# A change to a kernel

A Trainium2 kernel in raw Bass. Each change is traced through the code before it is run; then its result is given, and at the end why.

## The inputs

From the reference program:

~~~python
kernel_name = 'mk_decoder_postln_d1_seqx_r4_ea8e71'
~~~

The reference program's inputs, by name, type and shape:

~~~text
x: float32 [32, 256, 256]
ctx_1024: float32 [32, 256, 256]
mask_Bx1x1xS2_ik0: int32 [32, 1, 1, 256]
L0_attn_wq: float32 [256, 256]
L0_attn_wk: float32 [256, 256]
L0_attn_wv: float32 [256, 256]
L0_xattn_Wq: float32 [256, 256]
L0_xattn_bq: float32 [256]
L0_xattn_Wk: float32 [256, 256]
L0_xattn_bk: float32 [256]
L0_xattn_Wv: float32 [256, 256]
L0_xattn_bv: float32 [256]
L0_xattn_Wo: float32 [256, 256]
L0_xattn_bo: float32 [256]
L0_ffn_router_w: float32 [256, 8]
L0_ffn_router_b: float32 [8]
L0_ffn_w1: float32 [8, 256, 1024]
L0_ffn_b1: float32 [8, 1024]
L0_ffn_w2: float32 [8, 1024, 256]
L0_ffn_b2: float32 [8, 256]
~~~

## The kernel

This version passes the check below. Parts that the changes do not touch are left out, as marked.

~~~python
from contextlib import ExitStack
import numpy as np
import concourse.bass as bass
from concourse import mybir
F32 = mybir.dt.float32
BF16 = mybir.dt.bfloat16
U32 = mybir.dt.uint32
I32 = mybir.dt.int32
ALU = mybir.AluOpType
ACT = mybir.ActivationFunctionType
AX = mybir.AxisListType
P = 128
D = 256
H = 16
R = D // H
S = 256
T2 = S // P
KD = D // P
SLOTS = 6
DATA = SLOTS * R
MASKED = DATA + 3
STACK = MASKED + 3
# ... lines 23 to 25 left out
SELF, CROSS = 0, 1
Q, K = 0, 1
PART_SLOTS = {Q: [(0, 2, 4), (1, 3), (5,)], K: [(0, 3, 5), (1, 2), (4,)]}
def bf16_parts(value):
    parts, rest = [], np.float32(value)
    for _ in range(3):
        part = (np.float32(rest).reshape(1).view(np.uint32) & np.uint32(0xFFFF0000)).view(np.float32)[0]
        parts.append(float(part))
        rest = np.float32(rest - part)
# ... lines 35 to 38 left out
        self.sem, self.per = sem, per
    def count(self, b, k=None):
        return b * self.per + (self.per if k is None else k)
    def due(self, b, k=None):
        value = self.count(b, k)
        return not isinstance(value, int) or value > 0
# ... lines 45 to 50 left out
def attention(nc, x_rows, x_cols, ctx_cols, mask_cols, w_self, w_cross, biases, tables, router, x2_out,
              slots, logits, NB):
    ctx = ExitStack()
    with ctx:
        def sb(name, shape, dt=F32):
            return ctx.enter_context(nc.sbuf_tensor(name, shape, dt))
# ... lines 57 to 60 left out
        wqk = [sb(f"wqk{t}", [P, KD, 2 * D]) for t in (SELF, CROSS)]
# ... lines 62 to 65 left out
        bias_qk = sb("bias_qk", [P, 2 * D])
# ... lines 67 to 70 left out
        ident = sb("ident", [P, P])
# ... lines 72 to 77 left out
        src = [sb("xT", [P, KD, S]), sb("ctxT", [P, KD, S])]
        x_res = sb("x_res", [P, T2, D])
        qk = [sb(f"qk{t}", [P, T2, 2 * D]) for t in (SELF, CROSS)]
        rot = sb("rot", [P, T2, 2 * D])
        rest = sb("rest", [P, T2, 2 * D])
        rest2 = sb("rest2", [P, T2, 2 * D])
        parts = [sb(f"parts{t}", [P, T2, 2, H, STACK], BF16) for t in (SELF, CROSS)]
        stack = [sb(f"stack{t}", [P, 2, H, S], BF16) for t in (SELF, CROSS)]
# ... lines 86 to 91 left out
        nrows = sb("nrows", [3 * H, S], BF16)
        prob = sb("prob", [P, 4, 2 * S])
        outT = [sb(f"outT{t}", [P, 4, S]) for t in (SELF, CROSS)]
# ... lines 95 to 97 left out
        stats = sb("stats", [P, T2, 6])
        mv = [sb(f"mv{t}", [P, T2, 2]) for t in (SELF, CROSS)]
        rstd = [sb(f"rstd{t}", [P, T2]) for t in (SELF, CROSS)]
        veps = [sb(f"veps{t}", [P, T2]) for t in (SELF, CROSS)]
        minus_half = sb("minus_half", [P, T2])
        x1 = sb("x1", [P, T2, D])
        x1b = sb("x1b", [P, T2, D])
        x1T = sb("x1T", [P, KD, S])
        att2 = sb("att2", [P, T2, D])
        attT = sb("attT", [P, KD, S])
        y2 = sb("y2", [P, T2, D])
        stats2 = sb("stats2", [P, T2, 6])
        x2 = sb("x2", [P, T2, D])
        x2T = sb("x2T", [P, KD, S])
        zero = sb("zero", [P, 8 * D])
# ... lines 113 to 121 stand in the diff
        max_in = both("max_in", 48)
        x2_sent = steps("x2_sent", 16)
        consts = steps("consts", 8)
        masks = steps("masks", 6)
        zeroed = steps("zeroed", 1)
        slots_zero = ctx.enter_context(nc.semaphore("slots_zero"))
        v_mm = both("v_mm", 1)
        v_ev = both("v_ev", 1)
        qk_mm = both("qk_mm", 2)
        qk_ev = both("qk_ev", 6, 2)
        split_p = both("split_p", 6, 9)
        split_a = both("split_a", 6)
        split_v = both("split_v", 10)
        tr_mm = both("tr_mm", 8)
        tr_evq = both("tr_evq", 4)
        tr_evk = both("tr_evk", 4)
# ... lines 138 to 141 left out
        neg_ev = both("neg_ev", 1)
# ... lines 143 to 147 left out
        ln = both("ln", 12, 11)
        ln_r = both("ln_r", 2)
        col_mm = both("col_mm", 1)
        col_ev = both("col_ev", 1)
# ... lines 152 to 154 left out
        x2T_ev = steps("x2T_ev", 1)
        r_mm = steps("r_mm", 1)
        r_ev = steps("r_ev", 1)
        fences = {e: ctx.enter_context(nc.semaphore("fence_" + e)) for e in ("pool", "pe", "dve")}
        def slots_of(emit, eng, loop_first=3):
# ... lines 160 to 163 left out
            first = min(loop_first, NB + 2)
            for i in range(first):
                step(i)
            if first <= last_full:
                with eng.Fori(first, last_full + 1) as i:
                    step(i)
                first = last_full + 1
            for i in range(first, NB + 2):
                step(i)
        def there(b):
            return not isinstance(b, int) or 0 <= b < NB
        def before(T, b):
            other = b - 2 if T == SELF else b + 1
            return min(other, NB - 1) if isinstance(other, int) else other
        def by_head(a, t):
            return a[:, t, :].rearrange("p (c h r) -> p c h r", c=2, h=H)
        def put_parts(copy, Y, t, part, n, level):
            more = [x for x in PART_SLOTS[part][n] if n == 2 or x != n]
# ... lines 182 to 191 stand in the diff
            if isinstance(b, int) and b == 0:
                a = cols[0:1]
            else:
                a = cols[bass.ds(b, 1)]
            sp.dma_start(src[T][:, :, :], a.rearrange("b (k p) s -> p (b k) s", p=P)).then_inc(src_in[T].sem, 16)
        def load_res(sp, b):
            a = x_rows[0:1] if isinstance(b, int) and b == 0 else x_rows[bass.ds(b, 1)]
            sp.dma_start(x_res[:, :, :], a.rearrange("b (t p) d -> p (b t) d", p=P)).then_inc(res_in.sem, 16)
        @block.sync
        def _(sp):
            loads = [
                (wqk[SELF][:, :, :], w_self["qk"].rearrange("(k p) n -> p k n", p=P)),
# ... lines 204 to 233 left out
            def emit(i, X, Y, bX, bY):
# ... lines 235 to 249 left out
                if there(bX):
                    sp.wait_ge(neg_ev[X].sem, neg_ev[X].count(bX))
                    if max_in[X].due(bX - 1):
                        sp.wait_ge(max_in[X].sem, max_in[X].count(bX - 1))
                    for j in range(3):
                        sp.dma_start(stack[X][MASKED + j:MASKED + j + 1, Q, :, :],
                                     nrows[j * H:(j + 1) * H, :]).then_inc(max_in[X].sem, 16)
            slots_of(emit, sp)
            sp.wait_ge(x2_sent.sem, x2_sent.count(NB - 1))
            sp.wait_ge(slots_zero, slots.shape[0] // (8 * P) * 16)
        @block.tensor
        def _(pe):
# ... lines 262 to 312 stand in the diff
                if h % 4 == 0:
                    pe.wait_ge(tr_evq[X].sem, tr_evq[X].count(b, h // 4 + 1))
                    pe.wait_ge(tr_evk[X].sem, tr_evk[X].count(b, h // 4 + 1))
                if h >= 2:
                    pe.wait_ge(s_max[X].sem, s_max[X].count(b, h - 1))
                elif h == 0:
                    if s_max[1 - X].due(before(X, b)):
                        pe.wait_ge(s_max[1 - X].sem, s_max[1 - X].count(before(X, b)))
                    if s_max[X].due(b - 1):
                        pe.wait_ge(s_max[X].sem, s_max[X].count(b - 1))
                for t in range(T2):
                    mm = nc.tensor.matmul(ps_s[:, h % 2, t, :], stack[X][0:MASKED, Q, h, t * P:(t + 1) * P],
                                          stack[X][0:MASKED, K, h, :], start=True, stop=True)
                mm.then_inc(s_mm[X].sem, 1)
            def shifted(Y, b, h):
# ... lines 328 to 336 left out
                for t in range(T2):
                    mm = nc.tensor.matmul(ps_e[:, h % 2, t, :], stack[Y][0:STACK, K, h, t * P:(t + 1) * P],
                                          stack[Y][0:STACK, Q, h, :], start=True, stop=True)
                mm.then_inc(e_mm[Y].sem, 1)
            def with_values(Y, b, h):
                pe.wait_ge(e_exp[Y].sem, e_exp[Y].count(b, h + 1))
                if h == 0:
                    pe.wait_ge(v_ev[Y].sem, v_ev[Y].count(b))
                    if pv_ev[1 - Y].due(before(Y, b)):
                        pe.wait_ge(pv_ev[1 - Y].sem, pv_ev[1 - Y].count(before(Y, b)))
                    if pv_ev[Y].due(b - 1):
                        pe.wait_ge(pv_ev[Y].sem, pv_ev[Y].count(b - 1))
                elif h % 4 == 0:
                    pe.wait_ge(pv_ev[Y].sem, pv_ev[Y].count(b, h // 4))
                q = h % 4 * 32
                for t in range(T2):
                    mm = nc.tensor.matmul(ps_o[q:q + 32, 0:S], val[Y][:, t, h, :],
                                          prob[:, h % 4, t * S:(t + 1) * S], start=(t == 0), stop=(t == T2 - 1))
# ... lines 355 to 408 stand in the diff
                    if there(bY) and 4 <= n < H + 4:
# ... lines 410 to 434 stand in the diff
                make_stack(SELF, 0, g)
            slots_of(emit, pe)
        @block.scalar
        def _(act):
            def stack_q(Y, b, g):
                act.wait_ge(tr_mm[Y].sem, tr_mm[Y].count(b, 2 * g + 1))
# ... lines 441 to 458 stand in the diff
                    act.wait_ge(pv_mm[Y].sem, pv_mm[Y].count(b, h - 3))
                elif h == 0:
                    if pv_mm[1 - Y].due(before(Y, b)):
                        act.wait_ge(pv_mm[1 - Y].sem, pv_mm[1 - Y].count(before(Y, b)))
# ... lines 463 to 466 left out
            def out_columns(Y, b, g):
# ... lines 468 to 471 left out
                nc.scalar.copy(outT[Y][:, g, :], ps_o[:, 0:S]).then_inc(pv_ev[Y].sem, 1)
            def columns(X, b):
                act.wait_ge(col_mm[X].sem, col_mm[X].count(b))
                if X == SELF:
                    if qk_mm[CROSS].due(b - 1):
                        act.wait_ge(qk_mm[CROSS].sem, qk_mm[CROSS].count(b - 1))
                else:
# ... lines 479 to 505 stand in the diff
            slots_of(emit, act)
        @block.vector
        def _(dve):
            nc.vector.memset(zero[:, :], 0.0).then_inc(zeroed.sem, 1)
            for T in (SELF, CROSS):
                nc.vector.memset(val[T][:, :, :, :], 1.0).then_inc(consts.sem, 1)
                nc.vector.memset(parts[T][:, :, :, :, :], 0.0).then_inc(consts.sem, 1)
                dve.wait_ge(consts.sem, consts.count(0, 3 * T + 2))
                for t in range(T2):
                    nc.vector.memset(parts[T][:, t, Q, :, DATA:MASKED], 1.0)
                    last = nc.vector.memset(parts[T][:, t, K, :, MASKED:STACK], 1.0)
# ... lines 517 to 526 left out
            for j, part in enumerate(bf16_parts(MASK_VALUE)):
                nc.vector.tensor_scalar(mask_all[:, :, :, 1 + j], by_tile, part, None, ALU.mult).then_inc(masks.sem, 1)
            dve.wait_ge(consts.sem, consts.count(0))
            def maxima(X, b, h):
                dve.wait_ge(s_mm[X].sem, s_mm[X].count(b, h + 1))
                if h == 0:
                    if neg[X].due(b - 1):
                        dve.wait_ge(neg[X].sem, neg[X].count(b - 1))
                    if neg[1 - X].due(before(X, b)):
                        dve.wait_ge(neg[1 - X].sem, neg[1 - X].count(before(X, b)))
                nc.vector.tensor_reduce(smax[:, :, h], ps_s[:, h % 2, :, :], AX.X, ALU.max).then_inc(s_max[X].sem, 1)
            def values(X, b):
# ... lines 539 to 545 stand in the diff
                    bias = bias_v[:, :].rearrange("p (h r) -> p h r", h=H).unsqueeze(1).to_broadcast([P, T2, H, R])
                    nc.vector.tensor_tensor(val[X][:, :, :, 0:R], rows, bias, ALU.add).then_inc(v_ev[X].sem, 1)
            def queries_keys(Y, b, t):
                dve.wait_ge(qk_mm[Y].sem, qk_mm[Y].count(b, t + 1))
                if split_p[Y].due(b - 1):
# ... lines 551 to 564 stand in the diff
                  .then_inc(qk_ev[Y].sem, 1)
                nc.vector.tensor_tensor(turned[:, :, 1, :], pairs[:, :, 0, :], sin, ALU.mult).then_inc(qk_ev[Y].sem, 1)
# ... lines 567 to 599 stand in the diff
                                            ALU.subtract, ALU.mult).then_inc(s.sem, 1)
# ... lines 601 to 607 stand in the diff
                    if s.due(b - 1):
                        dve.wait_ge(s.sem, s.count(b - 1))
                    if ln[1 - X].due(before(X, b)):
                        dve.wait_ge(ln[1 - X].sem, ln[1 - X].count(before(X, b)))
                nc.vector.reciprocal(rden[:, t, :], heads[:, :, R]).then_inc(s.sem, 1)
                dve.wait_ge(s.sem, s.count(b, 2 * t + 1))
                nc.vector.tensor_tensor(dst[:, t, :].rearrange("p (h r) -> p h r", h=H), heads[:, :, 0:R],
                                        rden[:, t, :].unsqueeze(2).to_broadcast([P, H, R]), ALU.mult)\
                  .then_inc(s.sem, 1)
            def first_norm(b):
                dve.wait_ge(res_in.sem, res_in.count(b))
# ... lines 619 to 670 stand in the diff
            slots_of(emit, dve)
        @block.gpsimd
# ... lines 673 to 679 stand in the diff
                if Y == CROSS:
                    ready()
                    nc.gpsimd.tensor_copy(mask_now[:, :, :], mask_all[:, bass.ds(b, 1), :, :]
                                          .rearrange("p b t m -> p (b t) m")).then_inc(split_p[Y].sem, 1)
                    pool.wait_ge(split_p[Y].sem, split_p[Y].count(b, tally.one()))
                    ready()
                    for t in range(T2):
                        nc.gpsimd.tensor_copy(parts[Y][:, t, K, :, DATA:MASKED],
                                              mask_now[:, t, 1:4].unsqueeze(1).to_broadcast([P, H, 3]))\
                          .then_inc(split_p[Y].sem, 1)
                        tally.one()
                for t in range(T2):
                    pool.wait_ge(qk_ev[Y].sem, qk_ev[Y].count(b, (t + 1) * qk_ev[Y].per // T2))
                    ready()
                    if Y == SELF:
                        nc.gpsimd.tensor_tensor(qk[Y][:, t, :], qk[Y][:, t, :], rot[:, t, :], ALU.add)\
                          .then_inc(split_p[Y].sem, 1)
                    else:
                        nc.gpsimd.tensor_scalar(qk[Y][:, t, D:2 * D], qk[Y][:, t, D:2 * D], mask_now[:, t, 0:1],
                                                None, ALU.mult).then_inc(split_p[Y].sem, 1)
                    tally.one()
                if split_v[1 - Y].due(before(Y, b)):
# ... lines 702 to 707 stand in the diff
                        ready()
                        nc.gpsimd.tensor_tensor(by_head(left, t), by_head(level, t),
                                                parts[Y][:, t, :, :, n * R:(n + 1) * R], ALU.subtract)\
                          .then_inc(split_p[Y].sem, 1)
                        tally.one()
                assert tally.n == split_p[Y].per
            def negated_maxima(X, b):
# ... lines 715 to 726 left out
                level = nmax
                for j in range(3):
# ... lines 729 to 731 left out
                    if j < 2:
# ... lines 733 to 737 left out
                        level = new
            def inverse_deviation(X, b):
                pool.wait_ge(ln[X].sem, ln[X].count(b, 10 if X == SELF else 9))
                ready()
                nc.gpsimd.tensor_scalar(veps[X][:, :], mv[X][:, :, 1], EPS, None, ALU.add).then_inc(ln_r[X].sem, 1)
                pool.wait_ge(ln_r[X].sem, ln_r[X].count(b, 1))
                ready()
                nc.gpsimd.tensor_tensor(rstd[X][:, :], veps[X][:, :], minus_half[:, :], ALU.pow).then_inc(ln_r[X].sem, 1)
            def residual_with_bias(b):
                pool.wait_ge(ln[SELF].sem, ln[SELF].count(b))
                if ln[CROSS].due(b - 1, 5):
                    pool.wait_ge(ln[CROSS].sem, ln[CROSS].count(b - 1, 5))
                ready()
# ... lines 751 to 775 stand in the diff
TOP = 2
TILES = 32 * T2
CAP = -(-32 * S * 5 // (E * 4))
ROWS = E * CAP
SKIP = 4 * ROWS
CT = 5
CHUNK = CT * P
CHUNKS = ROWS // CHUNK
HALF = CHUNK // 2
FT = F // P
GT = 4
GROUPS = TILES // GT
CHOSEN = 6 + 5 + 1 + 5 + 4
def routing(nc, logits, tables, slot_s, slot_g, weight):
    ctx = ExitStack()
    with ctx:
        def sb(name, shape, dt=F32):
            return ctx.enter_context(nc.sbuf_tensor(name, shape, dt))
        def sem(name):
            return ctx.enter_context(nc.semaphore(name))
# ... lines 796 to 803 left out
        left = sb("left", [P, TILES, E])
# ... lines 805 to 811 left out
        work = sb("work", [P, TILES, E])
# ... lines 813 to 817 left out
        loaded, step, exp_done, counted = sem("r_loaded"), sem("r_step"), sem("r_exp"), sem("r_counted")
# ... lines 819 to 924 left out
        self.sems, self.per = sems, per
    def count(self, q, parity):
        return q * (self.per // 2) + (self.per - parity * (self.per // 2))
    def due(self, q):
        return not isinstance(q, int) or q >= 0
def dispatch(nc, x2_dram, slots, slot_s):
    with ExitStack() as ctx:
        rows = ctx.enter_context(nc.sbuf_tensor("d_rows", [P, 2, GT, D], F32))
        index = ctx.enter_context(nc.sbuf_tensor("d_index", [P, 2, TOP, GT], U32))
        def sem(name):
            return ctx.enter_context(nc.semaphore(name))
# ... lines 936 to 970 left out
def experts(nc, slots, results, ident_dram, w1, b1, w2, b2):
    per_expert = CAP // CHUNK
    with ExitStack() as ctx:
        def sb(name, shape, dt=F32):
            return ctx.enter_context(nc.sbuf_tensor(name, shape, dt))
        def sem(name):
            return ctx.enter_context(nc.semaphore(name))
        ident = sb("m_ident", [P, P])
# ... lines 979 to 982 left out
        rows = sb("m_rows", [P, 2, CT, D])
# ... lines 984 to 986 left out
        ps_t = ctx.enter_context(nc.psum_tensor("m_ps_t", [P, 2, 512], F32))
        ps_h = ctx.enter_context(nc.psum_tensor("m_ps_h", [P, 4, 512], F32))
        ps_o = ctx.enter_context(nc.psum_tensor("m_ps_o", [P, 2, 512], F32))
# ... lines 990 to 1132 left out
        index = sb("c_index", [P, 2, TOP, GT], U32)
        w_now = sb("c_weight", [P, 2, TOP, GT])
        rows = sb("c_rows", [P, 2, GT, D])
        got = [sb(f"c_got{c}", [P, 2, GT, D]) for c in range(TOP)]
        stats = sb("c_stats", [P, 2, GT, 6])
# ... lines 1138 to 1141 left out
        done = sb("c_done", [P, 2, GT, D])
# ... lines 1143 to 1151 left out
        out_rows = out.rearrange("b s d -> (b s) d")
# ... lines 1153 to 1186 left out
            def inverse_deviation(q, u):
                pool.wait_ge(summed.sem, summed.count(q, 4 * GT))
                pool.wait_ge(const, 1)
                pool.sem_inc(fences[0])
                nc.gpsimd.tensor_scalar(veps[:, u, :], mv[:, u, :, 1], EPS, None, ALU.add).then_inc(inv.sem, 1)
                pool.wait_ge(inv.sem, inv.count(q, 1))
                pool.sem_inc(fences[0])
                nc.gpsimd.tensor_tensor(rstd[:, u, :], veps[:, u, :], minus_half[:, :], ALU.pow).then_inc(inv.sem, 1)
# ... lines 1195 to 1242 left out
    NB = 32
# ... lines 1244 to 1268 left out
    cos, sin = rope_tables()
# ... lines 1270 to 1307 left out
~~~

## The check

Each version is built for the chip and then run in the instruction-level simulator with its race detector on. The run must end, and the outputs must be finite and agree with the reference within bounds. A version can fail by a data race, a semaphore race, a deadlock, NaN or inf, wrong values, a read of memory that it has not written, or a refusal by the build. The simulator fills memory that was never written with NaN and refuses most reads of bytes that still belong to an earlier tile.

## Change 1, to the kernel above

~~~diff
--- before.py
+++ after.py
@@ -113,9 +113,8 @@
         ps_s = ctx.enter_context(nc.psum_tensor("ps_s", [P, 2, T2, S], F32))
         ps_e = ctx.enter_context(nc.psum_tensor("ps_e", [P, 2, T2, S], F32))
         ps_o = ctx.enter_context(nc.psum_tensor("ps_o", [P, 512], F32))
-        ps_t = ctx.enter_context(nc.psum_tensor("ps_t", [P, 2, 4, S], BF16))
-        ps_p = ctx.enter_context(nc.psum_tensor("ps_p", [P, 512], F32))
-        ps_pb = ps_p[:, :].bitcast(BF16)
+        ps_w = ctx.enter_context(nc.psum_tensor("ps_w", [P, 3, 512], F32))
+        ps_wb = ps_w[:, :, :].bitcast(BF16)
         load_w = steps("load_w", 16 * 16)
         src_in = both("src_in", 16)
         res_in = steps("res_in", 16)
@@ -182,10 +181,47 @@
             slots = parts[Y][:, t, part, :, 0:DATA].rearrange("p h (s r) -> p h s r", r=R)
             return copy(slots[:, :, more[0]:more[-1] + 1:2, :], by_head(level, t)[:, part]
                         .unsqueeze(2).to_broadcast([P, H, len(more), R]))
-        def first_step(Y):
-            return 3 if Y == SELF else 6
-        def stack_steps(Y):
-            return (13, 15, 17, 19) if Y == SELF else (16, 17, 18, 19)
+        at = [dict(out_rows=(1, 2), values=3, norm=3, normed=5, columns=6, max_rows=18),
+              dict(out_rows=(1, 2), values=3, columns=4, project_out=6, norm=7, normed=10, x2_columns=11, route=13,
+                   max_rows=18)]
+        for_y = []
+        for first, stacks in ((3, (13, 15, 17, 19)), (7, (17, 18, 19, 20))):
+            for_y.append(dict(project=(first, first + 1), split_a=(first + 2, first + 3, first + 4, first + 5, first + 6),
+                              split_v=tuple(first + d for d in (3, 4, 6, 7, 8, 9)), stack=stacks))
+        uses = []
+        for X, Y in ((SELF, CROSS), (CROSS, SELF)):
+            for n in range(21):
+                for name in ("out_rows", "values", "columns", "project_out", "x2_columns", "route"):
+                    where = at[X].get(name, ())
+                    for k, step in enumerate(where if isinstance(where, tuple) else (where,)):
+                        if step == n:
+                            uses.append((name, X, k))
+                if n in for_y[Y]["project"]:
+                    uses.append(("project", Y, for_y[Y]["project"].index(n)))
+                if n == at[X]["max_rows"]:
+                    uses.append(("max_rows", X, 0))
+                if n in for_y[Y]["stack"]:
+                    g = for_y[Y]["stack"].index(n)
+                    uses += [("stack_q", Y, g), ("stack_k", Y, g)]
+        def bank(name, T, k=0):
+            return uses.index((name, T, k)) % 3
+        def work(name, T, k=0):
+            return ps_w[:, bank(name, T, k), :]
+        def work_b(name, T, k=0):
+            return ps_wb[:, bank(name, T, k), :]
+        def reader(name, T, b, k=0):
+            return {
+                "out_rows": (ln[T], b, 2 + 2 * k), "values": (v_ev[T], b, 1), "columns": (col_ev[T], b, 1),
+                "project_out": (ln[CROSS], b, 5), "x2_columns": (x2T_ev, b, 1), "route": (r_ev, b, 1),
+                "project": (qk_ev[T], b, (k + 1) * qk_ev[T].per // T2), "max_rows": (neg_ev[T], b, 1),
+                "stack_q": (tr_evq[T], b, k + 1), "stack_k": (tr_evk[T], b, k + 1),
+            }[name]
+        def readers_after(i):
+            found = {}
+            for name, T, k in uses[[n for n, u in enumerate(uses) if u == ("max_rows", SELF, 0)][0]:]:
+                b = i + 1 if T == SELF else i - 1 if name in ("values", "max_rows") else i - 2
+                found[bank(name, T, k)] = reader(name, T, b, k)
+            return found
         block = ctx.enter_context(nc.Block())
         def load_src(sp, T, b):
             cols = (x_cols, ctx_cols)[T]
@@ -262,51 +298,47 @@
             pe.wait_ge(load_w.sem, load_w.count(0, load_w.per))
             pe.wait_ge(consts.sem, consts.count(0))
             pe.wait_ge(masks.sem, masks.count(0))
-            held = [None]
-            def take_bank(reader):
-                if held[0] is not None:
-                    steps_of, b, k = held[0]
-                    pe.wait_ge(steps_of.sem, steps_of.count(b, k))
-                held[0] = reader
+            held = {}
+            def take_bank(name, T, b, k=0):
+                n = bank(name, T, k)
+                if n in held:
+                    steps_of, at_b, at_k = held[n]
+                    pe.wait_ge(steps_of.sem, steps_of.count(at_b, at_k))
+                held[n] = reader(name, T, b, k)
             def values(X, b):
                 pe.wait_ge(src_in[X].sem, src_in[X].count(b))
-                take_bank((v_ev[X], b, 1))
+                take_bank("values", X, b)
                 for t in range(T2):
                     for k in range(KD):
-                        mm = nc.tensor.matmul(ps_p[:, t * D:(t + 1) * D], src[X][:, k, t * P:(t + 1) * P],
+                        mm = nc.tensor.matmul(work("values", X)[:, t * D:(t + 1) * D], src[X][:, k, t * P:(t + 1) * P],
                                               wv[X][:, k, :], start=(k == 0), stop=(k == KD - 1))
                 mm.then_inc(v_mm[X].sem, 1)
             def project(Y, b, t):
-                take_bank((qk_ev[Y], b, (t + 1) * qk_ev[Y].per // T2))
+                take_bank("project", Y, b, t)
                 pe.wait_ge(src_in[Y].sem, src_in[Y].count(b))
                 if Y == CROSS:
                     pe.wait_ge(col_ev[SELF].sem, col_ev[SELF].count(b))
                 rows = slice(t * P, (t + 1) * P)
                 if Y == SELF:
                     for k in range(KD):
-                        mm = nc.tensor.matmul(ps_p[:, :], src[SELF][:, k, rows], wqk[SELF][:, k, :],
+                        mm = nc.tensor.matmul(work("project", Y, t), src[SELF][:, k, rows], wqk[SELF][:, k, :],
                                               start=(k == 0), stop=(k == KD - 1))
                 else:
                     for part, left in ((Q, x1T), (K, src[CROSS])):
                         for k in range(KD):
-                            mm = nc.tensor.matmul(ps_p[:, part * D:(part + 1) * D], left[:, k, rows],
+                            mm = nc.tensor.matmul(work("project", Y, t)[:, part * D:(part + 1) * D], left[:, k, rows],
                                                   wqk[CROSS][:, k, part * D:(part + 1) * D],
                                                   start=(k == 0), stop=(k == KD - 1))
                 mm.then_inc(qk_mm[Y].sem, 1)
             def make_stack(Y, b, g):
                 for split in (split_p, split_a, split_v):
                     pe.wait_ge(split[Y].sem, split[Y].count(b))
-                for part, ev in ((Q, tr_evq), (K, tr_evk)):
-                    if g:
-                        pe.wait_ge(ev[Y].sem, ev[Y].count(b, g))
-                    else:
-                        if ev[1 - Y].due(before(Y, b)):
-                            pe.wait_ge(ev[1 - Y].sem, ev[1 - Y].count(before(Y, b)))
-                        if ev[Y].due(b - 1):
-                            pe.wait_ge(ev[Y].sem, ev[Y].count(b - 1))
+                for part, name in ((Q, "stack_q"), (K, "stack_k")):
+                    take_bank(name, Y, b, g)
+                    columns_of = work_b(name, Y, g).rearrange("p (h s) -> p h s", h=4)
                     for j in range(4):
                         for t in range(T2):
-                            mm = nc.tensor.transpose(ps_t[0:STACK, part, j, t * P:(t + 1) * P],
+                            mm = nc.tensor.transpose(columns_of[0:STACK, j, t * P:(t + 1) * P],
                                                      parts[Y][:, t, part, 4 * g + j, :], ident_b[:, :])
                     mm.then_inc(tr_mm[Y].sem, 1)
             def scores(X, b, h):
@@ -355,54 +387,54 @@
                 mm.then_inc(pv_mm[Y].sem, 1)
             def out_rows(X, b, t):
                 pe.wait_ge(pv_ev[X].sem, pv_ev[X].count(b))
-                take_bank((ln[X], b, 2 + 2 * t))
+                take_bank("out_rows", X, b, t)
                 for g in range(4):
-                    mm = nc.tensor.transpose(ps_p[:, g * P:(g + 1) * P], outT[X][:, g, t * P:(t + 1) * P], ident[:, :])
+                    mm = nc.tensor.transpose(work("out_rows", X, t)[:, g * P:(g + 1) * P], outT[X][:, g, t * P:(t + 1) * P], ident[:, :])
                 mm.then_inc(o_mm[X].sem, 1)
             def columns(X, b):
                 pe.wait_ge(ln[X].sem, ln[X].count(b, 12 if X == SELF else 4))
-                take_bank((col_ev[X], b, 1))
+                take_bank("columns", X, b)
                 rows = x1 if X == SELF else att2
                 for k in range(KD):
                     for t in range(T2):
-                        mm = nc.tensor.transpose(ps_p[:, k * S + t * P:k * S + (t + 1) * P],
+                        mm = nc.tensor.transpose(work("columns", X)[:, k * S + t * P:k * S + (t + 1) * P],
                                                  rows[:, t, k * P:(k + 1) * P], ident[:, :])
                 mm.then_inc(col_mm[X].sem, 1)
             def project_out(b):
                 pe.wait_ge(col_ev[CROSS].sem, col_ev[CROSS].count(b))
-                take_bank((ln[CROSS], b, 5))
+                take_bank("project_out", CROSS, b)
                 for t in range(T2):
                     for k in range(KD):
-                        mm = nc.tensor.matmul(ps_p[:, t * D:(t + 1) * D], attT[:, k, t * P:(t + 1) * P],
+                        mm = nc.tensor.matmul(work("project_out", CROSS)[:, t * D:(t + 1) * D], attT[:, k, t * P:(t + 1) * P],
                                               wo[:, k, :], start=(k == 0), stop=(k == KD - 1))
                 mm.then_inc(proj_mm.sem, 1)
             def x2_columns(b):
                 pe.wait_ge(ln[CROSS].sem, ln[CROSS].count(b))
-                take_bank((x2T_ev, b, 1))
+                take_bank("x2_columns", CROSS, b)
                 for k in range(KD):
                     for t in range(T2):
-                        mm = nc.tensor.transpose(ps_p[:, k * S + t * P:k * S + (t + 1) * P],
+                        mm = nc.tensor.transpose(work("x2_columns", CROSS)[:, k * S + t * P:k * S + (t + 1) * P],
                                                  x2[:, t, k * P:(k + 1) * P], ident[:, :])
                 mm.then_inc(x2T_mm.sem, 1)
             def route(b):
                 pe.wait_ge(x2T_ev.sem, x2T_ev.count(b))
-                take_bank((r_ev, b, 1))
+                take_bank("route", CROSS, b)
                 for t in range(T2):
                     for k in range(KD):
-                        mm = nc.tensor.matmul(ps_p[:, t * 8:(t + 1) * 8], x2T[:, k, t * P:(t + 1) * P],
+                        mm = nc.tensor.matmul(work("route", CROSS)[:, t * 8:(t + 1) * 8], x2T[:, k, t * P:(t + 1) * P],
                                               rw[:, k, :], start=(k == 0), stop=(k == KD - 1))
                 mm.then_inc(r_mm.sem, 1)
             def max_rows(X, b):
                 pe.wait_ge(neg[X].sem, neg[X].count(b))
-                take_bank((neg_ev[X], b, 1))
+                take_bank("max_rows", X, b)
                 pe.sem_inc(fences["pe"])
                 for t in range(T2):
-                    mm = nc.tensor.transpose(ps_pb[0:3 * H, t * P:(t + 1) * P],
+                    mm = nc.tensor.transpose(work_b("max_rows", X)[0:3 * H, t * P:(t + 1) * P],
                                              nparts[:, t, :, :].rearrange("p a h -> p (a h)"), ident_b[:, :])
                 mm.then_inc(neg_mm[X].sem, 1)
             def emit(i, X, Y, bX, bY):
-                if X == SELF and (not isinstance(i, int) or i >= 2):
-                    held[0] = (neg_ev[CROSS], i - 2, 1)
+                if X == SELF and (not isinstance(i, int) or 3 <= i < NB):
+                    held.update(readers_after(i - 1))
                 for n in range(21):
                     if there(bX) and n < H:
                         scores(X, bX, n)
@@ -410,25 +442,25 @@
                         shifted(Y, bY, n - 4)
                     if there(bY) and n >= 5:
                         with_values(Y, bY, n - 5)
-                    if there(bX - 1) and n < 2:
-                        out_rows(X, bX - 1, n)
-                    if there(bX) and n == 2:
+                    if there(bX - 1) and n in at[X]["out_rows"]:
+                        out_rows(X, bX - 1, at[X]["out_rows"].index(n))
+                    if there(bX) and n == at[X]["values"]:
                         values(X, bX)
-                    if there(bX - 1) and n == (4 if X == SELF else 5):
+                    if there(bX - 1) and n == at[X]["columns"]:
                         columns(X, bX - 1)
                     if there(bX - 1) and X == CROSS:
-                        if n == 7:
+                        if n == at[X]["project_out"]:
                             project_out(bX - 1)
-                        if n == 10:
+                        if n == at[X]["x2_columns"]:
                             x2_columns(bX - 1)
-                        if n == 12:
+                        if n == at[X]["route"]:
                             route(bX - 1)
-                    if there(bY + 1) and n - first_step(Y) in range(T2):
-                        project(Y, bY + 1, n - first_step(Y))
-                    if there(bX) and n == 18:
+                    if there(bY + 1) and n in for_y[Y]["project"]:
+                        project(Y, bY + 1, for_y[Y]["project"].index(n))
+                    if there(bX) and n == at[X]["max_rows"]:
                         max_rows(X, bX)
-                    if there(bY + 1) and n in stack_steps(Y):
-                        make_stack(Y, bY + 1, stack_steps(Y).index(n))
+                    if there(bY + 1) and n in for_y[Y]["stack"]:
+                        make_stack(Y, bY + 1, for_y[Y]["stack"].index(n))
             project(SELF, 0, 0)
             project(SELF, 0, 1)
             for g in range(4):
@@ -441,18 +473,18 @@
                 if e_mm[Y].due(b - 1, 4 * g + 4):
                     act.wait_ge(e_mm[Y].sem, e_mm[Y].count(b - 1, 4 * g + 4))
                 nc.scalar.copy(stack[Y][0:STACK, Q, 4 * g:4 * g + 4, :],
-                               ps_t[0:STACK, Q, :, :]).then_inc(tr_evq[Y].sem, 1)
+                               work_b("stack_q", Y, g)[0:STACK].rearrange("p (h s) -> p h s", h=4)).then_inc(tr_evq[Y].sem, 1)
             def split_steps(Y, b, n):
                 if n == 0 and tr_mm[Y].due(b - 1):
                     act.wait_ge(tr_mm[Y].sem, tr_mm[Y].count(b - 1))
-                for t in range(T2):
-                    if n != 1:
-                        act.wait_ge(split_p[Y].sem, split_p[Y].count(b, split_p[Y].per - 6 + n + t + 1))
-                        slot = n // 2
-                        nc.scalar.copy(parts[Y][:, t, :, :, slot * R:(slot + 1) * R],
-                                       by_head((qk[Y], rest)[slot], t)).then_inc(split_a[Y].sem, 1)
-                    else:
+                if n == 2:
+                    for t in range(T2):
                         put_parts(nc.scalar.copy, Y, t, Q, 0, qk[Y]).then_inc(split_a[Y].sem, 1)
+                    return
+                slot, t = (0, n) if n < 2 else (1, n - 3)
+                act.wait_ge(split_p[Y].sem, split_p[Y].count(b, split_p[Y].per - 6 + 2 * slot + t + 1))
+                nc.scalar.copy(parts[Y][:, t, :, :, slot * R:(slot + 1) * R],
+                               by_head((qk[Y], rest)[slot], t)).then_inc(split_a[Y].sem, 1)
             def exponentials(Y, b, h):
                 act.wait_ge(e_mm[Y].sem, e_mm[Y].count(b, h + 1))
                 if h >= 4:
@@ -479,27 +511,27 @@
                     if proj_mm.due(b - 1):
                         act.wait_ge(proj_mm.sem, proj_mm.count(b - 1))
                 nc.scalar.copy((x1T if X == SELF else attT)[:, :, :],
-                               ps_p[:, :].rearrange("p (k s) -> p k s", k=KD)).then_inc(col_ev[X].sem, 1)
+                               work("columns", X).rearrange("p (k s) -> p k s", k=KD)).then_inc(col_ev[X].sem, 1)
             def x2_columns(b):
                 act.wait_ge(x2T_mm.sem, x2T_mm.count(b))
                 if r_mm.due(b - 1):
                     act.wait_ge(r_mm.sem, r_mm.count(b - 1))
-                nc.scalar.copy(x2T[:, :, :], ps_p[:, :].rearrange("p (k s) -> p k s", k=KD)).then_inc(x2T_ev.sem, 1)
+                nc.scalar.copy(x2T[:, :, :], work("x2_columns", CROSS).rearrange("p (k s) -> p k s", k=KD)).then_inc(x2T_ev.sem, 1)
             def emit(i, X, Y, bX, bY):
                 for n in range(21):
                     if there(bY) and 4 <= n < H + 4:
                         exponentials(Y, bY, n - 4)
                     if there(bY) and n >= 5 and (n - 5) % 4 == 3:
                         out_columns(Y, bY, (n - 5) // 4)
-                    if there(bX - 1) and n == (4 if X == SELF else 5):
+                    if there(bX - 1) and n == at[X]["columns"]:
                         columns(X, bX - 1)
-                    if there(bX - 1) and X == CROSS and n == 10:
+                    if there(bX - 1) and X == CROSS and n == at[X]["x2_columns"]:
                         x2_columns(bX - 1)
-                    if there(bY + 1) and n - first_step(Y) in (1, 2, 5):
-                        split_steps(Y, bY + 1, (1, 2, 5).index(n - first_step(Y)))
-                    if there(bY + 1) and n in stack_steps(Y):
-                        stack_q(Y, bY + 1, stack_steps(Y).index(n))
-            for n in range(3):
+                    if there(bY + 1) and n in for_y[Y]["split_a"]:
+                        split_steps(Y, bY + 1, for_y[Y]["split_a"].index(n))
+                    if there(bY + 1) and n in for_y[Y]["stack"]:
+                        stack_q(Y, bY + 1, for_y[Y]["stack"].index(n))
+            for n in range(5):
                 split_steps(SELF, 0, n)
             for g in range(4):
                 stack_q(SELF, 0, g)
@@ -539,7 +571,7 @@
                 dve.wait_ge(v_mm[X].sem, v_mm[X].count(b))
                 if pv_mm[X].due(b - 1):
                     dve.wait_ge(pv_mm[X].sem, pv_mm[X].count(b - 1))
-                rows = ps_p[:, :].rearrange("p (t h r) -> p t h r", t=T2, h=H)
+                rows = work("values", X).rearrange("p (t h r) -> p t h r", t=T2, h=H)
                 if X == SELF:
                     nc.vector.tensor_copy(val[X][:, :, :, 0:R], rows).then_inc(v_ev[X].sem, 1)
                 else:
@@ -551,14 +583,14 @@
                     for split in (split_p, split_a, split_v):
                         dve.wait_ge(split[Y].sem, split[Y].count(b - 1))
                 if Y == CROSS:
-                    nc.vector.tensor_tensor(qk[Y][:, t, :], ps_p[:, :], bias_qk[:, :], ALU.add)\
+                    nc.vector.tensor_tensor(qk[Y][:, t, :], work("project", Y, t), bias_qk[:, :], ALU.add)\
                       .then_inc(qk_ev[Y].sem, 1)
                     return
-                pairs = ps_p[:, :].rearrange("p (h c r) -> p h c r", c=2, r=R // 2)
+                pairs = work("project", Y, t).rearrange("p (h c r) -> p h c r", c=2, r=R // 2)
                 cos = rope_c[:, t, :].unsqueeze(1).to_broadcast([P, 2 * 2 * H, R // 2])
                 sin = rope_s[:, t, :].unsqueeze(1).to_broadcast([P, 2 * H, R // 2])
                 nc.vector.tensor_tensor(qk[Y][:, t, :].rearrange("p (m r) -> p m r", r=R // 2),
-                                        ps_p[:, :].rearrange("p (m r) -> p m r", r=R // 2), cos, ALU.mult)\
+                                        work("project", Y, t).rearrange("p (m r) -> p m r", r=R // 2), cos, ALU.mult)\
                   .then_inc(qk_ev[Y].sem, 1)
                 turned = rot[:, t, :].rearrange("p (h c r) -> p h c r", c=2, r=R // 2)
                 nc.vector.scalar_tensor_tensor(turned[:, :, 0, :], pairs[:, :, 1, :], -1.0, sin, ALU.mult, ALU.mult)\
@@ -567,33 +599,35 @@
             def split_steps(Y, b, n):
                 if n == 0 and tr_mm[Y].due(b - 1):
                     dve.wait_ge(tr_mm[Y].sem, tr_mm[Y].count(b - 1))
-                for t in range(T2):
-                    dve.wait_ge(split_p[Y].sem, split_p[Y].count(b, split_p[Y].per - 6 + 2 * n + t + 1))
-                    for part in (K,) if n == 0 else (Q, K):
-                        put_parts(nc.vector.tensor_copy, Y, t, part, n, (qk[Y], rest, rest2)[n])\
-                          .then_inc(split_v[Y].sem, 1)
+                level, t = divmod(n, T2)
+                dve.wait_ge(split_p[Y].sem, split_p[Y].count(b, split_p[Y].per - 6 + n + 1))
+                for part in (K,) if level == 0 else (Q, K):
+                    put_parts(nc.vector.tensor_copy, Y, t, part, level, (qk[Y], rest, rest2)[level])\
+                      .then_inc(split_v[Y].sem, 1)
             def stack_k(Y, b, g):
                 dve.wait_ge(tr_mm[Y].sem, tr_mm[Y].count(b, 2 * g + 2))
                 if e_mm[Y].due(b - 1, 4 * g + 4):
                     dve.wait_ge(e_mm[Y].sem, e_mm[Y].count(b - 1, 4 * g + 4))
                 nc.vector.tensor_copy(stack[Y][0:STACK, K, 4 * g:4 * g + 4, :],
-                                      ps_t[0:STACK, K, :, :]).then_inc(tr_evk[Y].sem, 1)
+                                      work_b("stack_k", Y, g)[0:STACK].rearrange("p (h s) -> p h s", h=4)).then_inc(tr_evk[Y].sem, 1)
             def max_rows(X, b):
                 dve.wait_ge(neg_mm[X].sem, neg_mm[X].count(b))
                 if max_in[1 - X].due(before(X, b)):
                     dve.wait_ge(max_in[1 - X].sem, max_in[1 - X].count(before(X, b)))
                 if max_in[X].due(b - 1):
                     dve.wait_ge(max_in[X].sem, max_in[X].count(b - 1))
-                nc.vector.tensor_copy(nrows[:, :], ps_pb[0:3 * H, 0:S]).then_inc(neg_ev[X].sem, 1)
-            def layernorm(X, b, at, rows, st, out):
+                nc.vector.tensor_copy(nrows[:, :], work_b("max_rows", X)[0:3 * H, 0:S]).then_inc(neg_ev[X].sem, 1)
+            def mean_and_variance(X, b, done, rows, st):
                 s = ln[X]
-                dve.wait_ge(s.sem, s.count(b, at))
+                dve.wait_ge(s.sem, s.count(b, done))
                 for t in range(T2):
                     nc.vector.bn_stats(st[:, t, :], rows[:, t, :]).then_inc(s.sem, 1)
-                dve.wait_ge(s.sem, s.count(b, at + 2))
+                dve.wait_ge(s.sem, s.count(b, done + 2))
                 dve.sem_inc(fences["dve"])
                 for t in range(T2):
                     nc.vector.bn_aggr(mv[X][:, t, :], st[:, t, :]).then_inc(s.sem, 1)
+            def normalise(X, b, rows, out):
+                s = ln[X]
                 dve.wait_ge(ln_r[X].sem, ln_r[X].count(b))
                 for t in range(T2):
                     nc.vector.tensor_scalar(out[:, t, :], rows[:, t, :], mv[X][:, t, 0:1], rstd[X][:, t:t + 1],
@@ -601,7 +635,7 @@
             def divide(X, b, t):
                 s, dst = ln[X], (att, att2)[X]
                 dve.wait_ge(o_mm[X].sem, o_mm[X].count(b, t + 1))
-                heads = ps_p[:, :].rearrange("p (h r) -> p h r", h=H)
+                heads = work("out_rows", X, t).rearrange("p (h r) -> p h r", h=H)
                 if t == 0:
                     if col_mm[X].due(b - 1):
                         dve.wait_ge(col_mm[X].sem, col_mm[X].count(b - 1))
@@ -619,52 +653,55 @@
                 dve.wait_ge(ln[SELF].sem, ln[SELF].count(b, 4))
                 for t in range(T2):
                     nc.vector.tensor_tensor(y[:, t, :], att[:, t, :], x_res[:, t, :], ALU.add).then_inc(ln[SELF].sem, 1)
+                mean_and_variance(SELF, b, 6, y, stats)
+            def first_normed(b):
                 if col_mm[SELF].due(b - 1):
                     dve.wait_ge(col_mm[SELF].sem, col_mm[SELF].count(b - 1))
                 if x1b_made.due(b - 1):
                     dve.wait_ge(x1b_made.sem, x1b_made.count(b - 1))
-                layernorm(SELF, b, 6, y, stats, x1)
+                normalise(SELF, b, y, x1)
             def second_norm(b):
                 dve.wait_ge(proj_mm.sem, proj_mm.count(b))
                 dve.wait_ge(x1b_made.sem, x1b_made.count(b))
-                nc.vector.tensor_tensor(y2[:, :, :].rearrange("p t d -> p (t d)"), ps_p[:, :],
+                nc.vector.tensor_tensor(y2[:, :, :].rearrange("p t d -> p (t d)"), work("project_out", CROSS),
                                         x1b[:, :, :].rearrange("p t d -> p (t d)"), ALU.add).then_inc(ln[CROSS].sem, 1)
+                mean_and_variance(CROSS, b, 5, y2, stats2)
+            def second_normed(b):
                 if x2_sent.due(b - 1):
                     dve.wait_ge(x2_sent.sem, x2_sent.count(b - 1))
                 if x2T_mm.due(b - 1):
                     dve.wait_ge(x2T_mm.sem, x2T_mm.count(b - 1))
-                layernorm(CROSS, b, 5, y2, stats2, x2)
+                normalise(CROSS, b, y2, x2)
             def routing_logits(b):
                 dve.wait_ge(r_mm.sem, r_mm.count(b))
                 nc.vector.tensor_tensor(logits[:, bass.ds(b, 1), :, :].rearrange("p b t e -> p (b t) e"),
-                                        ps_p[:, 0:T2 * 8].rearrange("p (t e) -> p t e", e=8),
+                                        work("route", CROSS)[:, 0:T2 * 8].rearrange("p (t e) -> p t e", e=8),
                                         rb[:, :].unsqueeze(1).to_broadcast([P, T2, 8]), ALU.add).then_inc(r_ev.sem, 1)
             def emit(i, X, Y, bX, bY):
                 for n in range(21):
                     if there(bX) and n < H:
                         maxima(X, bX, n)
-                    if there(bX - 1) and n < 2:
-                        divide(X, bX - 1, n)
-                    if there(bX) and n == 2:
+                    if there(bX - 1) and n in at[X]["out_rows"]:
+                        divide(X, bX - 1, at[X]["out_rows"].index(n))
+                    if there(bX) and n == at[X]["values"]:
                         values(X, bX)
-                    if there(bX - 1) and X == SELF and n == 2:
-                        first_norm(bX - 1)
-                    if there(bX - 1) and X == CROSS:
-                        if n == 7:
-                            second_norm(bX - 1)
-                        if n == 12:
-                            routing_logits(bX - 1)
-                    if there(bY + 1) and n - first_step(Y) in range(T2):
-                        queries_keys(Y, bY + 1, n - first_step(Y))
-                    if there(bY + 1) and n - first_step(Y) in (3, 6, 8):
-                        split_steps(Y, bY + 1, (3, 6, 8).index(n - first_step(Y)))
-                    if there(bX) and n == 18:
+                    if there(bX - 1) and n == at[X]["norm"]:
+                        (first_norm, second_norm)[X](bX - 1)
+                    if there(bX - 1) and n == at[X]["normed"]:
+                        (first_normed, second_normed)[X](bX - 1)
+                    if there(bX - 1) and X == CROSS and n == at[X]["route"]:
+                        routing_logits(bX - 1)
+                    if there(bY + 1) and n in for_y[Y]["project"]:
+                        queries_keys(Y, bY + 1, for_y[Y]["project"].index(n))
+                    if there(bY + 1) and n in for_y[Y]["split_v"]:
+                        split_steps(Y, bY + 1, for_y[Y]["split_v"].index(n))
+                    if there(bX) and n == at[X]["max_rows"]:
                         max_rows(X, bX)
-                    if there(bY + 1) and n in stack_steps(Y):
-                        stack_k(Y, bY + 1, stack_steps(Y).index(n))
+                    if there(bY + 1) and n in for_y[Y]["stack"]:
+                        stack_k(Y, bY + 1, for_y[Y]["stack"].index(n))
             queries_keys(SELF, 0, 0)
             queries_keys(SELF, 0, 1)
-            for n in range(3):
+            for n in range(6):
                 split_steps(SELF, 0, n)
             for g in range(4):
                 stack_k(SELF, 0, g)
@@ -673,7 +710,7 @@
         def _(pool):
             def ready():
                 pool.sem_inc(fences["pool"])
-            def wholes_and_rests(Y, b):
+            def wholes_and_rests(Y, b, between):
                 tally = Tally()
                 if tr_mm[Y].due(b - 1):
                     pool.wait_ge(tr_mm[Y].sem, tr_mm[Y].count(b - 1))
@@ -702,6 +739,8 @@
                     pool.wait_ge(split_v[1 - Y].sem, split_v[1 - Y].count(before(Y, b)))
                     pool.wait_ge(split_a[1 - Y].sem, split_a[1 - Y].count(before(Y, b)))
                 for n, (level, left) in enumerate(((qk[Y], rest), (rest, rest2))):
+                    if n == 1:
+                        between()
                     for t in range(T2):
                         pool.wait_ge(split_a[Y].sem, split_a[Y].count(b, 4 * n + t + 1))
                         pool.wait_ge(split_p[Y].sem, split_p[Y].count(b, tally.n - 1))
@@ -751,25 +790,24 @@
                 nc.gpsimd.tensor_tensor(x1b[:, :, :], x1[:, :, :], bias_o[:, :].unsqueeze(1).to_broadcast([P, T2, D]),
                                         ALU.add).then_inc(x1b_made.sem, 1)
             def emit(i, X, Y, bX, bY):
-                if Y == CROSS:
+                def invert():
                     if there(bX - 1):
                         inverse_deviation(X, bX - 1)
-                    if there(bY + 1):
-                        wholes_and_rests(Y, bY + 1)
-                else:
-                    if there(bY + 1):
-                        wholes_and_rests(Y, bY + 1)
-                    if there(bX - 1):
-                        inverse_deviation(X, bX - 1)
-                    if there(bX):
-                        residual_with_bias(bX)
+                if X == SELF:
+                    invert()
+                if there(bY + 1):
+                    wholes_and_rests(Y, bY + 1, (lambda: None) if X == SELF else invert)
+                elif X == CROSS:
+                    invert()
+                if X == SELF and there(bX - 1):
+                    residual_with_bias(bX - 1)
                 if there(bX):
                     negated_maxima(X, bX)
             pool.wait_ge(load_w.sem, load_w.count(0, load_w.per))
             pool.wait_ge(consts.sem, consts.count(0))
             pool.wait_ge(masks.sem, masks.count(0))
             ready()
-            wholes_and_rests(SELF, 0)
+            wholes_and_rests(SELF, 0, lambda: None)
             slots_of(emit, pool)
 E = 8
 F = 1024
~~~

### Trace

1. The hunks, in order.
 - PSUM: `ps_t` (2 banks) and `ps_p` (1 bank) become `ps_w` `[P, 3, 512]` F32, with a BF16 view `ps_wb`.
 - New tables `at`, `for_y`, `uses`, and helpers `bank`, `work`, `work_b`, `reader`, `readers_after`.
 - PE: `take_bank` holds one reader per bank, `make_stack` loses its `tr_evq`/`tr_evk` waits, and `emit` reseeds `held`.
 - ACT: `split_steps` is cut into five parts, and the reads move to `work`.
 - DVE: `split_steps` is cut into six parts, `layernorm` is cut into `mean_and_variance` and `normalise`, and steps move.
 - POOL: `wholes_and_rests` gets `between`, and `residual_with_bias` moves from the CROSS half (`bX`) to the SELF half (`bX - 1`).

2. PSUM space. `ps_s` is 2*2*256*4 = 4096 B, 2 banks. `ps_e` takes 2, `ps_o` 1 and `ps_w` 3, for a total of 8. The Trainium skill (PSUM) gives 8 banks of 2 KiB. A BF16 stack needs 4*256*2 = 2048 B, exactly one bank. It fits.

3. The rotation of `uses`.
 - SELF half: out_rows 0, 1; values 2; columns 3; project CROSS 4, 5; at n=17 stack CROSS 0 as 6, 7; max_rows SELF 8; stack CROSS 1 as 9, 10; n=19: 11, 12; n=20: 13, 14.
 - CROSS half: out_rows 15, 16; values 17; project SELF 0 is 18; columns 19; project SELF 1 is 20; project_out 21; x2_columns 22; route 23; stacks 24 to 29; max_rows CROSS 30; last stack 31, 32.
 - That is 33 entries, so the rotation closes modulo 3. The order inside one n matches PE's `emit`.

4. Does each `reader` come after the last read of its bank?
 - `divide` increments `ln` at 2t+1 and 2t+2, and the second is the last read, which matches `2 + 2 * k`.
 - SELF `queries_keys` makes three increments per t, so 3 and 6 match `(k + 1) * 6 // 2`.
 - `project_out` is read at `ln[CROSS]` value 5, after the four of `divide`.
 - The removed `tr_ev` waits guarded only the old `ps_t`; `take_bank(name, Y, b, g)` now guards the bank. Closed.

5. The mapping of batches to halves. The removed line `held[0] = (neg_ev[CROSS], i - 2, 1)` named the last use in step i-1, so `max_rows(CROSS, bX)` in step i has bX = i-1. `readers_after` agrees: `i - 1 if name in ("values", "max_rows")`, else `i - 2` for CROSS and `i + 1` for SELF. `before(SELF, b) = b - 2` puts the SELF half first, with bX = i. A step is therefore SELF (bX = i, bY = i-2), then CROSS (bX = i-1, bY = i).

6. Does `held` go stale at the loop edges? Entering the loop at 3, `readers_after(2)` is used. The last three uses are max_rows CROSS (bank 0, batch 1) and stack SELF 3 (banks 1 and 2, batch 3). Earlier entries with a wrong batch, such as max_rows SELF given i+1, are overwritten. The bound `last_full` is left out. If the loop ends at NB-2, as `bY + 1 = i + 1 < NB` requires, step 31 reseeds and step 32 inherits integers. Nothing printed contradicts that.

7. Split counts. SELF `split_p` has per 6.
 - POOL gives the wholes 1, 2 and the subtractions 3 to 6.
 - ACT waits for 1, 2, then 3, 4, and increments `split_a` to 1, 2, then 3, 4 (the Q copies), then 5, 6. POOL waits for `4 * n + t + 1` = 1, 2, 5, 6.
 - DVE waits for 1 to 6, and its increments are 1+1+2+2+2+2 = 10, the per of `split_v`.
 - The counts agree.

8. The norm counts. SELF: 4, then 6, bn_stats 8, bn_aggr 10, normalise 12. CROSS: 5, 7, 9, 11. `inverse_deviation` waits for 10 and 9. The parts of the split layernorm carry the same waits as before. Closed.

9. POOL's move. Is the wait of `residual_with_bias` reachable from its new place? The function waits for `ln[SELF].count(b)` and, `if ln[CROSS].due(b - 1, 5)`, for `ln[CROSS].count(b - 1, 5)`. That protects `x1b` of batch b-1 until `second_norm(b - 1)` has read it. Old place: CROSS half of step i with b = bX = i-1; `second_norm(i-2)` belongs to the same half. New place: SELF half of step i with b = bX-1 = i-1; the wait still names batch i-2, whose `second_norm` is in the CROSS half of step i, one half later.

10. First trips.
 - i=0: `there(-1)` is false.
 - i=1: b=0, `count(-1, 5)` = -11+5 = -6, not due, so there is no wait; `x1b` of batch 0 is written.
 - i=2: b=1, POOL waits for `ln[CROSS]` >= 5. `ln[CROSS]` has had no increment: `divide(CROSS, 0)` runs first in step 2's CROSS half (bX-1 = 0), and value 5 comes from `second_norm(0)` at n=7 there.

11. Can DVE and PE reach that point while POOL waits? `second_norm(0)` waits for `proj_mm`, which PE raises in step 2, CROSS half, n=6. Before that, PE runs step 2's SELF half, with `max_rows(SELF, 2)` at n=18 doing `pe.wait_ge(neg[X].sem, neg[X].count(b))` for b=2. In POOL's `emit`, `negated_maxima(X, bX)` for (SELF, 2) stands after `residual_with_bias(1)`. Its increments of `neg` are in left-out lines. The printed `max_rows` on PE transposes `nparts` after that wait, and `maxima` on DVE waits for `neg` before rewriting `smax`. So `neg` comes from that POOL function, and no printed PE, DVE or ACT line raises it.

12. Can another path break the ring? Each engine's waits hold its own stream in program order, so POOL cannot pass the `ln[CROSS]` wait. Nor can PE pass the `neg[SELF]` wait. DVE also stops at n=18, since its `max_rows(SELF, 2)` waits for `neg_mm`, which PE has not given. The ring is: POOL waits for DVE's `ln[CROSS]` = 5, DVE needs PE's CROSS half, PE needs `neg[SELF]` of batch 2, and POOL gives that only after its wait. It holds on every schedule. The middle trip i=10 has the same form (batch 8's value 5 against `neg[SELF]` of batch 10) but is not reached.

13. The other POOL change. `between` calls `inverse_deviation(CROSS, i-2)` between the two levels of the SELF split. It needs `ln[CROSS]` = 9 from DVE n=7. By then DVE needs only split values 1 and 2 at n=6 and 7, given by the first level. PE's project_out at n=6 needs no split. No second ring appears there.

14. Weighing. The banks, reader counts and split counts hold on the printed lines. The moved `residual_with_bias(bX - 1)` waits in step 2 for an event that lies behind its own later `negated_maxima(SELF, 2)`. This is certain, and no data fault was found ahead of it in steps 0 and 1. The forecast is a deadlock in step 2 among POOL, PE and DVE.

Verdict before the run: it deadlocks (chance of passing: 4 in 100).

### Result

The version deadlocked.

~~~text
DeadlockException: Deadlock detected!
simulate(): machine quiescent with 5 timeline(s) still parked — deadlock:
  Core 0: PE waits for PL, PL waits for DVE, DVE waits for PE.
  The program has branches, so an instruction said to be still to come may never run.
  Core 0: PE is stuck at I-1233 (EventSemaphore, just before kernel.py:432): neg_self (Sem135) is 12 and must be >= 18. PL I-5870 (TensorScalarPtr, kernel.py:765) would add 1, but comes 5 instructions after I-5862, where PL is stuck; 17 more instructions would add to it.
  Core 0: PL is stuck at I-5862 (EventSemaphore, just before kernel.py:790): ln_cross (Sem152) is 0 and must be >= 5. DVE I-4749 (Reciprocal, kernel.py:646) would add 1, but comes 12 instructions after I-4730, where DVE is stuck; 54 more instructions would add to it.
  Core 0: DVE is stuck at I-4730 (EventSemaphore, just before kernel.py:619): neg_mm_self (Sem137) is 2 and must be >= 3. PE I-1235 (Matmult, kernel.py:432) would add 1, but comes 2 instructions after I-1233, where PE is stuck; 2 more instructions would add to it.
  Core 0: ACT is stuck at I-3624 (EventSemaphore, just before kernel.py:475): tr_mm_cross (Sem126) is 10 and must be >= 11. PE I-1247 (Matmult, kernel.py:341) would add 1, but comes 12 instructions after I-1233, where PE is stuck; 29 more instructions would add to it.
  Core 0: SP is stuck at I-112 (EventSemaphore, just before kernel.py:291): neg_ev_self (Sem139) is 2 and must be >= 3. DVE I-4731 (TensorCopy, kernel.py:619) would add 1, but comes 1 instruction after I-4730, where DVE is stuck; 2 more instructions would add to it.
~~~

## Trying a fix

Steps 9 to 12 found it. The stalled waits of the ring are POOL's `ln_cross` 0 of 5, PE's `neg_self` 12 of 18 and DVE's `neg_mm_self` 2 of 3, all in step 2's SELF half. The fault is `residual_with_bias(bX - 1)` placed under `X == SELF`.

~~~diff
--- before.py
+++ after.py
@@ -800,6 +800,6 @@
                 elif X == CROSS:
                     invert()
-                if X == SELF and there(bX - 1):
-                    residual_with_bias(bX - 1)
+                if X == CROSS and there(bX):
+                    residual_with_bias(bX)
                 if there(bX):
                     negated_maxima(X, bX)
~~~

In the CROSS half the residual still serves batch i-1, and `ln[CROSS]` 5 of batch i-2 comes from n=7 of that half, before PE needs POOL's next `neg`. `first_normed` asks only for the previous step's `x1b_made`, and the tail covers batch 31 at i=32. No count or space changes. The remaining risk is a race or a loop-edge bank fault that the early stop hid, so passing is likely but not assured. Chance of passing: 86 in 100.

The patched version passed the check.

The run confirms that restoring the call to the CROSS half lets the kernel finish with correct values in the simulator; the patched version was not run on a chip. It cures the ring and gives up the residual's move to the SELF half. "`first_normed` asks only" is false: it also waits for `col_mm[SELF]` and, through `normalise`, `ln_r[SELF]`. No run tested another hunk alone.

## Why change 1 failed

An in-order stream must not wait for an event that depends on its own later instructions; the code and the message give this rule. Before the change, `inverse_deviation(CROSS, i-2)` preceded the residual in the CROSS half and had already waited for the higher `ln[CROSS]` value 9. The Trainium skill on hangs names unsatisfiable semaphore waits as a cause, so a chip would likely hang too (not run).

The trace in hindsight. Steps 9 to 12 decided it and hold. A side step is false in its reasons. Step 13 says "By then DVE needs only split values 1 and 2 at n=6 and 7". `second_norm` precedes `split_steps` within n=7, so of the two only value 1 is needed before `ln[CROSS]` reaches 9. Nor are they "given by the first level": they come from the two additions before the levels, and the first level's subtractions give 3 and 4. The conclusion of step 13 stands, and the patched version keeps that `between` call. Step 6 rested partly on the left-out `last_full`, and step 11 inferred the source of `neg` from printed waits, since the lines that raise it are left out; the message supports the latter. The patched version's pass agrees with the bank rotation, reader table and split counts of steps 3 to 8, in the simulator only.

To carry over. When a call with a semaphore wait moves earlier in its engine's stream, as here to an earlier half of a software-pipelined step, find where the awaited increment is issued. Then check that no engine on the way there waits for something that the moved call's engine issues later.
